# A change to a kernel

A Trainium2 kernel in raw Bass. Each change is traced through the code before it is run; then its result is given, and at the end why.

## The inputs

The reference program's inputs, by name, type and shape:

~~~text
L0_attn_x: float32 [4, 1024, 128]
L0_attn_wq: float32 [128, 128]
L0_attn_wk: float32 [128, 128]
L0_attn_wv: float32 [128, 128]
L0_attn_wo: float32 [128, 128]
L0_attn_bo: float32 [128]
L0_attn_cw1: float32 [16, 32, 1]
L0_attn_cb1: float32 [16, 32]
L0_attn_cw2: float32 [16, 32, 32]
L0_attn_cb2: float32 [16, 32]
L0_attn_cw3: float32 [16, 1, 32]
L0_attn_cb3: float32 [16, 1]
L0_ffn_router_w: float32 [8, 128]
L0_ffn_w1: float32 [8, 128, 512]
L0_ffn_b1: float32 [8, 512]
L0_ffn_w2: float32 [8, 512, 128]
L0_ffn_b2: float32 [8, 128]
L1_attn_Wqkv: float32 [384, 128]
L1_attn_Wout: float32 [128, 128]
L1_attn_alpha: float32 [16, 4]
L1_attn_beta: float32 [16, 4]
L1_ffn_Wqkv: float32 [6, 128, 3072]
L1_ffn_q_scale: float32 [6, 64]
L1_ffn_k_scale: float32 [6, 64]
L1_ffn_Wo: float32 [6, 1024, 128]
L1_ffn_ln_g: float32 [6, 128]
L1_ffn_ln_b: float32 [6, 128]
L1_ffn_W1: float32 [6, 128, 682]
L1_ffn_b1: float32 [6, 682]
L1_ffn_W2: float32 [6, 341, 128]
L1_ffn_b2: float32 [6, 128]
~~~

## The kernel

This version passes the check below. Parts that the changes do not touch are left out, as marked.

~~~python
from contextlib import ExitStack, contextmanager
import numpy as np
import concourse.bass as bass
from concourse import mybir
F32 = mybir.dt.float32
BF16 = mybir.dt.bfloat16
I32 = mybir.dt.int32
ALU = mybir.AluOpType
ACT = mybir.ActivationFunctionType
AX = mybir.AxisListType
P = 128
D = 128
BATCH = 4
SEQ = 1024
NT = BATCH * SEQ // P
TB = SEQ // P
# ... lines 17 to 19 left out
    def sem(name):
        taken.append(nc.alloc_semaphore(name=f"{prefix}_{name}"))
        return taken[-1]
# ... lines 23 to 27 left out
def layernorm_rows(nc, name, src, dst, const, residual=False, first=None, last=None, park=None):
    with ExitStack() as ctx:
        sem = ctx.enter_context(stage_semaphores(nc, name))
# ... lines 31 to 34 left out
        part = ctx.enter_context(nc.sbuf_tensor(f"{name}_part", [P, TB, D], F32))
# ... lines 36 to 81 left out
def local_attention_stage(nc, y_all, const, dram):
    H, DH, WIN = 16, 8, 7
    PAD = WIN // 2
    WH = WIN * H
    with ExitStack() as ctx:
        def sb(name, shape, dt=F32):
            return ctx.enter_context(nc.sbuf_tensor("a_" + name, shape, dt))
        sem = ctx.enter_context(stage_semaphores(nc, "a"))
        ident = const["ident"]
        w_qkv = sb("w_qkv", [P, 3, D])
# ... lines 92 to 98 left out
        qt = sb("qt", [P, SEQ])
        kt = sb("kt", [P, SEQ + 2 * PAD])
# ... lines 101 to 106 left out
        rec = sb("rec", [P, TB, H])
# ... lines 108 to 130 left out
        sc_ready, sub_ready, exp_ready, fw_ready, fw_turned, fwt_ready, spread_done, out_done, stored = (
            sem(s) for s in ("sc_ready", "sub_ready", "exp_ready", "fw_ready", "fw_turned", "fwt_ready", "spread_done", "out_done", "stored"))
# ... lines 133 to 290 left out
def experts_stage(nc, y_all, const, dram):
    E, HID = 8, 512
    CAP = max(1, int(SEQ * 2.0 / E) + 1)
    HC = HID // P
    with ExitStack() as ctx:
        def sb(name, shape, dt=F32):
            return ctx.enter_context(nc.sbuf_tensor("b_" + name, shape, dt))
        sem = ctx.enter_context(stage_semaphores(nc, "b"))
        ident = const["ident"]
        router = sb("router", [P, E])
        ones = sb("ones", [P, P])
        before = sb("before", [P, P])
# ... lines 303 to 314 left out
        count = sb("count", [P, BATCH * E])
# ... lines 316 to 326 left out
        part = sb("part", [P, TB, D])
        ph = [ctx.enter_context(nc.psum_tensor(f"b_ph{k}", [P, 512], F32)) for k in range(4)]
        py = [ctx.enter_context(nc.psum_tensor(f"b_py{k}", [P, 4, D], F32)) for k in range(2)]
        pm = [ctx.enter_context(nc.psum_tensor(f"b_pm{k}", [P, 512], F32)) for k in range(2)]
        c_in, ones_ready, xin_ready, turned, xt_ready, routed, logit_ready = (
            sem(s) for s in ("c_in", "ones_ready", "xin_ready", "turned", "xt_ready", "routed", "logit_ready"))
# ... lines 333 to 342 left out
        with nc.Block() as block:
            @block.sync
            def _(eng):
                eng.dma_start(router[:, :], dram["b_router"]).then_inc(c_in, 16)
                eng.dma_start(before[:, :], dram["b_before"]).then_inc(c_in, 16)
                def step(b, e, m, u, n):
                    eng.wait_ge(expert_used, n * 2)
                    one = bass.ds(e, 1)
# ... lines 351 to 357 left out
            def _(eng):
# ... lines 359 to 364 left out
            def _(eng):
# ... lines 366 to 373 left out
                for n in range(NT):
                    mm = eng.matmul(ph[0][:, n * E:(n + 1) * E], xt[:, n * P:(n + 1) * P], router[:, :], start=True, stop=True,
                                    skip_group_check=True)
# ... lines 377 to 405 left out
            def _(eng):
# ... lines 407 to 425 left out
            def _(eng):
# ... lines 427 to 446 left out
                rows = score[:].rearrange("p b e t -> p (b e) t")
# ... lines 448 to 465 left out
                eng.tensor_reduce(count[:, :], above[:], AX.X, ALU.add).then_inc(count_ready, 1)
# ... lines 467 to 487 left out
                def step(b, e, m, u, n):
                    eng.wait_ge(w_in[u], (n + 1) * (16 * W_DMAS))
                    for half in range(2):
                        tiles = slice(4 * half, 4 * half + 4)
                        eng.wait_ge(y_done, m * 2 + half + 1)
                        eng.tensor_tensor(part[:, tiles, :], py[half][:], b2[u][:, :].unsqueeze(1).broadcast_to((P, 4, D)), ALU.add).then_inc(part_done, 1)
                        eng.drain()
                        gate = gates[:, bass.ds(m, 1), tiles].rearrange("p a t -> p (a t)").unsqueeze(2).broadcast_to((P, 4, D))
                        eng.tensor_tensor(part[:, tiles, :], part[:, tiles, :], gate, ALU.mult)
                        eng.drain()
                        rows_out = y_all[:, bass.ds(b * TB + 4 * half, 4), :]
                        eng.tensor_tensor(rows_out, rows_out, part[:, tiles, :], ALU.add)
                        eng.drain()
                    eng.sem_inc(expert_used, 1)
                pairs(eng, step)
def fourier_attention_stage(nc, y_all, const, dram):
    H, DH = 16, 8
    GROUP = 4
    Q_PART = (0, 0, 1, 0, 1, 2)
    K_PART = (0, 1, 0, 2, 1, 0)
    ROWS = 8 * len(Q_PART)
    FEAT = 2 * ROWS
    with ExitStack() as ctx:
        def sb(name, shape, dt=F32):
            return ctx.enter_context(nc.sbuf_tensor("c_" + name, shape, dt))
        sem = ctx.enter_context(stage_semaphores(nc, "c"))
        ident = const["ident"]
        ident_b = sb("ident_b", [P, P], BF16)
        mask_q = sb("mask_q", [P, P], BF16)
        mask_k = sb("mask_k", [P, P], BF16)
        w_qkv = sb("w_qkv", [P, 3, D])
        w_out = sb("w_out", [P, D])
        place = sb("place", [12, P])
        basis = sb("basis", [12, SEQ])
        xin = sb("xin", [P, TB, D])
        xt = sb("xt", [P, SEQ])
        qf = sb("qf", [P, SEQ])
        kf = sb("kf", [P, SEQ])
        qparts = sb("qparts", [P, 3, SEQ], BF16)
# ... lines 527 to 533 stand in the diff
        negm = sb("negm", [P, GROUP * TB])
        mrest = sb("mrest", [GROUP * TB, P])
        mrow = sb("mrow", [GROUP * TB, 2, P], BF16)
        ots = sb("ots", [P, 2, 512])
        rec = sb("rec", [P, 4, GROUP])
        on = sb("on", [P, TB, D])
# ... lines 540 to 548 stand in the diff
            d = 4 * blk
            return full + [[(d, 0, 512, 0, True)], [(d + 1, 128, 384, 0, True), (d + 3, 384, 128, 384, True)],
                           [(d + 2, 256, 256, 0, True)]]
        S2 = [(blk, hh, c, k == 0) for blk in range(2) for hh in range(GROUP) for k, c in enumerate(chunks(blk))]
        N1, N2 = GROUP * len(S1), len(S2)
# ... lines 554 to 559 stand in the diff
            sem(s) for s in ("xin_ready", "turned", "xt_ready", "qkv_done", "qkv_ready", "hi_ready"))
        s1_ready, mx_done, negm_ready, m_turned, m_ready, m_out, m_in = (
            sem(s) for s in ("s1_ready", "mx_done", "negm_ready", "m_turned", "m_ready", "m_out", "m_in"))
        vg_ready, s2_ready, exp_done, pv_done, o_read, o_turned, on_ready = (
            sem(s) for s in ("vg_ready", "s2_ready", "exp_done", "pv_done", "o_read", "o_turned", "on_ready"))
# ... lines 565 to 623 stand in the diff
                    mm.then_inc(turned, 1)
                    eng.wait_ge(xt_ready, b + 1)
                    for k in range(2):
# ... lines 627 to 693 stand in the diff
                    mm.then_inc(on_turned, 1)
                    eng.wait_ge(ont_ready, b + 1)
                    for t in range(TB):
                        mm = eng.matmul(ps[:, 2 + t // 4, (t % 4) * P:(t % 4 + 1) * P], ont[:, t * P:(t + 1) * P], w_out[:, :],
# ... lines 698 to 703 stand in the diff
            def _(eng):
                eng.wait_ge(f_done, 1)
                eng.activation(kf[:, :], flat(ps[:, 0:2, :]), ACT.Copy).then_inc(f_ready, 1)
# ... lines 707 to 713 stand in the diff
                        eng.wait_ge(qkv_done, 3 * b + k + 1)
                        if k == 0:
                            eng.wait_ge(parts_ready, b + 1)
                            eng.wait_ge(out_dram_done, b * 32 + 16)
                        eng.activation(dst[:, :], flat(ps[:, 2 + 2 * k:4 + 2 * k, :]), ACT.Copy,
                                       scale=(float(DH) ** -0.5 if k == 0 else 1.0)).then_inc(qkv_ready, 1)
                        eng.drain()
# ... lines 721 to 799 stand in the diff
    FF = int(D * 4 * 2 / 3)
    FFC = [(0, 128), (128, 128), (256, FF - 256)]
    TB = SEQ // P
    TILES = LAYERS * NT
    FFO = [(2,) + FFC[2], (0,) + FFC[0], (1,) + FFC[1]]
    FB = 2 * P
    with ExitStack() as ctx:
        def sb(name, shape, dt=F32):
            return ctx.enter_context(nc.sbuf_tensor("d_" + name, shape, dt))
        sem = ctx.enter_context(stage_semaphores(nc, "d"))
        ident, neg_half = const["ident"], const["neg_half"]
        y_all = token_rows(y_store)
# ... lines 812 to 820 left out
        qk_scale_rows = sb("qk_scale_rows", [P, 2, 2, DH])
        rot = sb("rot", [P, 2, 2, 2, TB, DH])
        mask = sb("mask", [P, TB, 2 * WIN], BF16)
        ident_b = sb("ident_b", [P, P], BF16)
# ... lines 825 to 829 left out
        qk_raw = sb("qk_raw", [P, 2, HEADS, DH])
        qk_sq = sb("qk_sq", [P, 2, HEADS, DH])
# ... lines 832 to 838 left out
        qt = sb("qt", [P, 8, P])
        kt = sb("kt", [P, 8, WIN + P])
# ... lines 841 to 858 left out
        def bank(b):
            return pair[b // 2][:, b % 2, :]
        QK_AT = ((2, 0, 3, 6), (6, 4, 5, 1))
        TURN_AT = ((7, 0, 5, 4), (7, 6, 5, 7))
        V_AT = ((2, 0), (1, 4))
        SP = [pair[k][:].rearrange("p o (j c) -> p o j c", c=2 * WIN) for k in (2, 1)]
# ... lines 865 to 867 left out
        zeroed, begun, begun_act, begun_dve, ended, ended_act, ended_dve, tmp_act, tmp_dve = (
            sem(s) for s in ("zeroed", "begun", "begun_act", "begun_dve", "ended", "ended_act", "ended_dve", "tmp_act", "tmp_dve"))
        tab_in, weights_in, rot_in, rot_ready = sem("tab_in"), sem("weights_in"), sem("rot_in"), sem("rot_ready")
        passed, kcarry = sem("passed"), sem("kcarry")
# ... lines 872 to 890 left out
        def run(eng, slot, layer_start=None, half_way=None):
# ... lines 892 to 915 left out
        with nc.Block() as block:
            @block.sync
            def _(eng):
                for dst, src in ((mask, "d_mask"), (ident_b, "ident_b"), (center, "d_center"), (keep, "d_keep"), (mean_col, "d_mean_col")):
                    eng.dma_start(dst[:], dram[src]).then_inc(tab_in, 16)
                def load(layer, par):
                    one, to = bass.ds(layer, 1), bass.ds(par, 1)
# ... lines 923 to 933 left out
                def load_w2(l):
                    one = bass.ds(l, 1)
# ... lines 936 to 942 left out
                def slot(n, u, f):
                    if f:
# ... lines 945 to 950 left out
                        for w in range(4):
                            r = slice(32 * w, 32 * w + 32)
                            eng.dma_start(band[u][r, w, :, :], own_t[r, :, :]).then_inc(band_ready, 16)
                            to = band[u][32 * w - 32:32 * w, w, :, :] if w else band_prev[u][96:128, :, :]
# ... lines 955 to 991 left out
            def _(eng):
                eng.wait_ge(tab_in, 80)
                for g in range(8):
# ... lines 995 to 997 left out
                    got = bank(g % 4)
# ... lines 999 to 1194 left out
            def _(eng):
# ... lines 1196 to 1206 left out
                def slot(n, u, k, live):
                    p = u
                    a, s, f, g = live(0), live(1), live(2), live(3)
                    odd, late = u == 1 and live(5), u == 1 and live(7)
# ... lines 1211 to 1223 left out
                    def turned(c):
# ... lines 1225 to 1229 left out
                        src = bank(TURN_AT[u][c]).rearrange("p (j t) -> p j t", t=P)
# ... lines 1231 to 1307 left out
            def _(eng):
                eng.memset(ones[:, :], 1.0)
                eng.memset(xs[64:128, 0:4 * (SEQ + 1)].rearrange("p (b c) -> p b c", b=4)[:, :, 0:1], 0.0)
                for g in range(8):
                    eng.wait_ge(begun, g + 1)
                    got = bank(g % 4)
# ... lines 1314 to 1328 left out
                def slot(n, u, k, live):
# ... lines 1330 to 1352 left out
                    def rotated():
# ... lines 1354 to 1359 left out
                        heads = qk_part[1 - p][:].rearrange("p a h d -> p (a h) d")
                        eng.tensor_tensor(heads, heads, rnorm[:, :].unsqueeze(2).broadcast_to((P, 2 * HEADS, DH)),
                                          ALU.mult).then_inc(rope_ready, 1)
                    def centred():
                        eng.wait_ge(s_ready, n)
                        if g:
                            eng.wait_ge(blocks_ready, n - 2)
                        scored = SP[u].rearrange("p o j k -> p (o j) k")
                        eng.tensor_reduce(smax[:], scored, AX.X, ALU.max)
                        eng.drain()
                        eng.tensor_tensor(probs[1 - p][:], scored, smax[:, :].unsqueeze(2).broadcast_to((P, HEADS, 2 * WIN)),
                                          ALU.subtract).then_inc(sub_ready, 1)
                    if a:
                        par, i = eng.snap(parity(n)), eng.snap(n % TB)
                    def total():
# ... lines 1375 to 1379 left out
                        eng.reciprocal(prec[:], psum_row[:]).then_inc(rec_ready, 1)
                    def gated():
                        par_f = eng.snap(parity(n - 7))
                        for at, (c, lo, w) in enumerate(FFO):
# ... lines 1384 to 1386 left out
                            eng.scalar_tensor_tensor(out=hid[0:w, c, :], in0=bank(W1_AT[c])[0:w, FB:2 * FB],
                                                     scalar=b1[0:w, bass.ds(par_f, 1), c:c + 1].rearrange("p l c -> p (l c)"), in1=gate[0:w, c, :],
                                                     op0=ALU.add, op1=ALU.mult).then_inc(hid_ready, 1)
                    def second_residual():
                        par_f, at = eng.snap(parity(n - 8)), eng.snap(column(n - 8))
                        eng.wait_ge(w2_ready, k - 3)
                        for r, up in halves:
                            mm = eng.scalar_tensor_tensor(out=xs[r, bass.ds(at + up, FB)], in0=bank(W2_AT)[r, 0:FB],
                                                          scalar=b2[r, bass.ds(par_f, 1), :].rearrange("p l c -> p (l c)"),
                                                          in1=x1s[r, bass.ds(at + up, FB)], op0=ALU.add, op1=ALU.add)
                        mm.then_inc(x2_ready, 1)
                    def normalised():
# ... lines 1399 to 1401 left out
                        eng.tensor_tensor(xn[:, :], cx[:, :], bank(BC_AT)[:, 0:FB], ALU.mult)
                        eng.drain()
                        gb = ln_gb[:, bass.ds(par_f, 1), :].rearrange("p l c -> p (l c)")
                        eng.tensor_scalar(xn[:, :], xn[:, :], gb[:, 0:1], gb[:, 1:2], ALU.mult, ALU.add).then_inc(xn_ready, 1)
                    def first_residual():
                        at = eng.snap(column(n - 5))
                        eng.wait_ge(wo_ready, k - 1)
                        for r, up in halves:
                            mm = eng.tensor_tensor(x1s[r, bass.ds(at + up, FB)], xs[r, bass.ds(at + up, FB)], bank(WO_AT)[r, 0:FB], ALU.add)
                        mm.then_inc(x1_ready, 1)
                    if s:
                        rotated()
                    if u == 0:
                        if live(6):
                            eng.wait_ge(var_done, k - 2)
                            eng.tensor_scalar(var_eps[:, :], bank(VAR_AT)[:, 0:2], 1e-5, None, ALU.add).then_inc(ve_ready, 1)
                        if a:
                            cosine(0)
                        if live(8):
                            second_residual()
                        if f:
                            total()
                        if a:
# ... lines 1425 to 1434 stand in the diff
                        if f:
                            total()
                        if live(7):
                            gated()
                        if f:
                            blocks()
                        if live(5):
                            first_residual()
# ... lines 1443 to 1452 stand in the diff
                        eng.wait_ge(ended, g - 1)
                    at = (g // 2) * (SEQ + 1) + (g % 2) * 512 + 1
                    eng.tensor_copy(qk_part[g % 2][64:128].rearrange("p a h d -> p (a h d)")[:, 0:512], xs[64:128, at:at + 512]).then_inc(tmp_dve, 1)
                    if g % 2 == 1:
                        eng.wait_ge(ended, g + 1)
                        eng.tensor_copy(y_all[:, 4 * g:4 * g + 4, :], bank(1).rearrange("p (t d) -> p t d", d=D)).then_inc(ended_dve, 1)
                eng.wait_ge(ended_dve, 4)
            @block.gpsimd
            def _(eng):
                for z in (v_prev[0][:, :], v_prev[1][:, :], kt[:, :, 0:WIN], band[0][:], band[1][:]):
                    eng.memset(z, 0.0)
                eng.drain().then_inc(zeroed, 1)
                def layer_start(l):
                    eng.wait_ge(rot_ready, l + 1)
                    eng.sem_inc(passed, 1)
                def slot(n, u, k, live):
                    a, s, f = live(0), live(1), live(2)
                    even = u == 0 and live(6)
                    if even:
# ... lines 1472 to 1474 left out
                        eng.tensor_tensor(rstd_diag[:], ident[:, :].unsqueeze(1).broadcast_to((P, 2, P)), rstd[:, :].unsqueeze(2).broadcast_to((P, 2, P)),
                                          ALU.mult).then_inc(diag_ready, 1)
                    def normalise():
                        eng.wait_ge(rec_ready, n - 1)
                        eng.tensor_tensor(probs[u][:], probs[u][:], prec[:, :].unsqueeze(2).broadcast_to((P, HEADS, 2 * WIN)),
                                          ALU.mult).then_inc(pn_ready, 1)
# ... lines 1481 to 1503 left out
def build(nc, dram, out):
    with ExitStack() as ctx:
        def sb(name, shape, dt=F32):
            return ctx.enter_context(nc.sbuf_tensor(name, shape, dt))
        x_store = sb("x_all", [P, NT * D + BATCH])
        y_store = sb("y_all", [P, NT * D + BATCH])
        x_all, y_all = token_rows(x_store), token_rows(y_store)
        x_parked = nc.dram_tensor("x_parked", (P, NT * D), F32, kind="Internal").ap()
        const = {"ident": sb("ident", [P, P]), "neg_half": sb("neg_half", [P, 64])}
        made = ctx.enter_context(nc.semaphore("made"))
        with nc.Block() as block:
            @block.sync
            def _(eng):
                eng.dma_start(const["ident"][:, :], dram["ident"]).then_inc(made, 16)
                eng.wait_ge(made, 16)
            @block.gpsimd
            def _(eng):
# ... lines 1521 to 1533 left out
def tables():
# ... lines 1535 to 1546 left out
    for which, s in enumerate((scale, np.float32(1.0) / scale)):
# ... lines 1548 to 1569 left out
    parts = []
    for _ in range(3):
# ... lines 1572 to 1579 left out
def kernel(**inputs):
# ... lines 1581 to 1604 left out
    place = np.zeros((3, 4, 16, 2, 4), np.float32)
# ... lines 1606 to 1613 left out
    dram, ins = {}, {}
    for name in used:
        a = np.ascontiguousarray(arrays[name])
        ins["in_" + name] = a
        dram[name] = nc.dram_tensor("in_" + name, a.shape, mybir.dt.from_np(a.dtype), kind="ExternalInput").ap()
# ... lines 1619 to 1621 left out
~~~

## The check

Each version is built for the chip and then run in the instruction-level simulator with its race detector on. The run must end, and the outputs must be finite and agree with the reference within bounds. A version can fail by a data race, a semaphore race, a deadlock, NaN or inf, wrong values, a read of memory that it has not written, or a refusal by the build. The simulator fills memory that was never written with NaN and refuses most reads of bytes that still belong to an earlier tile.

## Change 1, to the kernel above

~~~diff
--- before.py
+++ after.py
@@ -527,7 +527,7 @@
         kparts = sb("kparts", [P, 3, SEQ], BF16)
         qp = sb("qp", [FEAT + 2, H, SEQ], BF16)
         kp = sb("kp", [FEAT + 2, H, SEQ], BF16)
-        ve = sb("ve", [P, TB, H, DH + 1])
+        ve = sb("ve", [P, 2, TB, H, DH + 1])
         vg = sb("vg", [P, TB, GROUP, 32])
         pt = [sb(f"pt{k}", [P, 512]) for k in range(4)]
         mx = sb("mx", [P, GROUP, TB, 2])
@@ -540,9 +540,10 @@
         ont = sb("ont", [P, SEQ])
         ps = ctx.enter_context(nc.psum_tensor("c_ps", [P, 8, 512], F32))
         S1B, S2B, OB, MB = (0, 1), (2, 3, 4, 5), 6, 7
-        q_dram = nc.dram_tensor("c_q_scratch", (3, P, SEQ), BF16, kind="Internal").ap()
+        q_dram = nc.dram_tensor("c_q_scratch", (BATCH, 3, P, SEQ), BF16, kind="Internal").ap()
         m_dram = nc.dram_tensor("c_m_scratch", (2, GROUP * TB, P), BF16, kind="Internal").ap()
-        k_dram = nc.dram_tensor("c_k_scratch", (3, P, SEQ), BF16, kind="Internal").ap()
+        k_dram = nc.dram_tensor("c_k_scratch", (BATCH, 3, P, SEQ), BF16, kind="Internal").ap()
+        f_dram = nc.dram_tensor("c_f_scratch", (3, P, SEQ), BF16, kind="Internal").ap()
         S1 = [(qt, k0, min(512, (qt + 1) * P - k0), (qt + 1) * P - k0 <= 512) for qt in range(TB) for k0 in range(0, (qt + 1) * P, 512)]
         def chunks(blk):
             full = [[(kt, 0, 512, 0, False)] for kt in range(4 * blk)]
@@ -554,6 +555,8 @@
         HALF = sum(1 for s in S2 if s[0] == 0)
         LAG = 2
         assert N1 % 2 == 0 and N2 % 4 == 0
+        NG = H // GROUP
+        first_in, passed = sem("first_in"), sem("passed")
         c_in, zeroed, f_done, f_ready, parts_ready, out_dram_done, placed = (
             sem(s) for s in ("c_in", "zeroed", "f_done", "f_ready", "parts_ready", "out_dram_done", "placed"))
         xin_ready, turned, xt_ready, qkv_done, qkv_ready, hi_ready = (
@@ -565,59 +568,106 @@
         on_turned, ont_ready, out_done, batch_done = (
             sem(s) for s in ("on_turned", "ont_ready", "out_done", "batch_done"))
         PARTS = len(Q_PART)
-        def groups(eng, b, body):
-            NG = H // GROUP
-            body(None, b * NG - 1, True)
+        PLACED = 16 * 2 * PARTS
+        def batches(eng, prepare, body, finish):
+            prepare(0)
+            body(None, 0, -1, True)
+            with eng.Fori(0, BATCH - 1) as b:
+                prepare(b + 1)
+                with eng.Fori(0, NG) as g:
+                    body(g, b, b * NG + g, True)
+                finish(b)
             with eng.Fori(0, NG - 1) as g:
-                body(g, b * NG + g, True)
-            body(NG - 1, b * NG + NG - 1, False)
+                body(g, BATCH - 1, (BATCH - 1) * NG + g, True)
+            body(NG - 1, BATCH - 1, BATCH * NG - 1, False)
+            finish(BATCH - 1)
         with nc.Block() as block:
             @block.sync
             def _(eng):
-                for dst, src in ((ident_b, "ident_b"), (mask_q, "c_mask_q"), (mask_k, "c_mask_k"), (w_qkv, "c_w_qkv"),
-                                 (w_out, "c_w_out"), (place, "c_place"), (basis, "c_basis")):
+                for dst, src in ((place, "c_place"), (basis, "c_basis"), (w_qkv, "c_w_qkv")):
+                    eng.dma_start(dst[:], dram[src]).then_inc(first_in, 16)
+                for dst, src in ((ident_b, "ident_b"), (mask_q, "c_mask_q"), (mask_k, "c_mask_k"), (w_out, "c_w_out")):
                     eng.dma_start(dst[:], dram[src]).then_inc(c_in, 16)
                 for r in range(PARTS):
                     eng.dma_start(qp[ROWS + 8 * r:ROWS + 8 * r + 8, :, :],
                                   dram["c_query_basis"][Q_PART[r]].unsqueeze(1).broadcast_to((8, H, SEQ))).then_inc(c_in, 16)
                 eng.dma_start(kp[FEAT:FEAT + 2, :, :], dram["c_ones"]).then_inc(c_in, 16)
                 eng.wait_ge(parts_ready, 1)
-                eng.dma_start(k_dram.rearrange("r p t -> p r t"), kparts[:]).then_inc(out_dram_done, 16)
+                eng.dma_start(f_dram.rearrange("r p t -> p r t"), kparts[:]).then_inc(out_dram_done, 16)
                 eng.wait_ge(out_dram_done, 16)
                 for r in range(PARTS):
                     eng.dma_start(kp[ROWS + 8 * r:ROWS + 8 * r + 8, :, :],
-                                  k_dram[K_PART[r]].rearrange("(h d) t -> d h t", d=DH)).then_inc(placed, 16)
+                                  f_dram[K_PART[r]].rearrange("(h d) t -> d h t", d=DH)).then_inc(placed, 16)
                 eng.wait_ge(placed, 16 * PARTS)
-                with eng.Fori(0, BATCH) as b:
+                def one(x, b):
+                    return x[bass.ds(b, 1)].rearrange("l r p t -> (l r) p t")
+                def keep_parts(b):
                     eng.wait_ge(parts_ready, b + 2)
-                    eng.wait_ge(out_done, b)
-                    eng.dma_start(q_dram.rearrange("r p t -> p r t"), qparts[:]).then_inc(out_dram_done, 16)
-                    eng.dma_start(k_dram.rearrange("r p t -> p r t"), kparts[:]).then_inc(out_dram_done, 16)
-                    eng.wait_ge(out_dram_done, b * 32 + 48)
+                    eng.dma_start(one(q_dram, b).rearrange("r p t -> p r t"), qparts[:]).then_inc(out_dram_done, 16)
+                    eng.dma_start(one(k_dram, b).rearrange("r p t -> p r t"), kparts[:]).then_inc(out_dram_done, 16)
+                def place_parts(b, g, heads=GROUP):
                     for r in range(PARTS):
-                        eng.dma_start(qp[8 * r:8 * r + 8, :, :], q_dram[Q_PART[r]].rearrange("(h d) t -> d h t", d=DH)).then_inc(placed, 16)
-                        eng.dma_start(kp[8 * r:8 * r + 8, :, :], k_dram[K_PART[r]].rearrange("(h d) t -> d h t", d=DH)).then_inc(placed, 16)
-                    with eng.Fori(0, H // GROUP) as g:
-                        eng.wait_ge(m_ready, b * (H // GROUP) + g + 1)
-                        eng.dma_start(m_dram.rearrange("r k q -> k r q"), mrow[:]).then_inc(m_out, 16)
-                        eng.wait_ge(m_out, (b * (H // GROUP) + g + 1) * 16)
-                        eng.dma_start(qp[FEAT:FEAT + 2, bass.ds(g * GROUP, GROUP), :],
-                                      m_dram.rearrange("r (h t) q -> r h (t q)", h=GROUP)).then_inc(m_in, 16)
-                eng.wait_ge(m_in, 16 * BATCH * (H // GROUP))
-            CONSTS = 7 + PARTS + 1
+                        for to, src, part in ((qp, q_dram, Q_PART[r]), (kp, k_dram, K_PART[r])):
+                            rows = src[bass.ds(b, 1), part, :, :].rearrange("l p t -> (l p) t").rearrange("(h d) t -> d h t", d=DH)
+                            eng.dma_start(to[8 * r:8 * r + 8, bass.ds(g * GROUP, GROUP), :],
+                                          rows[:, bass.ds(g * GROUP, GROUP), :]).then_inc(placed, 16)
+                def place_maxima(g, G):
+                    eng.wait_ge(m_ready, G + 1)
+                    eng.dma_start(m_dram.rearrange("r k q -> k r q"), mrow[:]).then_inc(m_out, 16)
+                    eng.wait_ge(m_out, (G + 1) * 16)
+                    eng.dma_start(qp[FEAT:FEAT + 2, bass.ds(g * GROUP, GROUP), :],
+                                  m_dram.rearrange("r (h t) q -> r h (t q)", h=GROUP)).then_inc(m_in, 16)
+                eng.sem_inc(passed, 1)
+                keep_parts(0)
+                eng.wait_ge(out_dram_done, 48)
+                for g in range(NG):
+                    place_parts(0, g)
+                place_maxima(0, 0)
+                with eng.Fori(0, BATCH - 1) as b:
+                    keep_parts(b + 1)
+                    with eng.Fori(1, NG) as g:
+                        place_maxima(g, b * NG + g)
+                        eng.wait_ge(out_dram_done, b * 32 + 80)
+                        eng.sem_inc(passed, 1)
+                        eng.wait_ge(s2_ready, (b * NG + g) * N2)
+                        place_parts(b + 1, g - 1)
+                    place_maxima(0, b * NG + NG)
+                    eng.wait_ge(s2_ready, (b * NG + NG) * N2)
+                    place_parts(b + 1, NG - 1)
+                with eng.Fori(1, NG) as g:
+                    place_maxima(g, (BATCH - 1) * NG + g)
+                eng.wait_ge(m_in, 16 * BATCH * NG)
+                eng.wait_ge(placed, 16 * PARTS + PLACED * BATCH * NG)
+            CONSTS = 4 + PARTS + 1
             @block.gpsimd
             def _(eng):
                 eng.memset(vg[:], 0.0)
                 eng.memset(ve[:], 1.0)
                 eng.drain().then_inc(zeroed, 1)
+                def split(parts, full, count):
+                    eng.wait_ge(hi_ready, count)
+                    for k in (1, 2):
+                        eng.tensor_tensor(full[:, :], full[:, :], parts[:, k - 1, :], ALU.subtract)
+                        eng.drain()
+                        eng.tensor_copy(parts[:, k, :], full[:, :])
+                        eng.drain()
+                def prepare(b):
+                    split(qparts, qf, 2 * b + 2)
+                    split(kparts, kf, 2 * b + 3)
+                    eng.sem_inc(parts_ready, 1)
+                split(kparts, kf, 1)
+                eng.sem_inc(parts_ready, 1)
+                prepare(0)
+                with eng.Fori(1, BATCH) as b:
+                    prepare(b)
             @block.tensor
             def _(eng):
-                eng.wait_ge(c_in, 16 * CONSTS)
+                eng.wait_ge(first_in, 48)
                 for s in range(2):
                     mm = eng.matmul(ps[:, s, :], place[:, :], basis[:, s * 512:(s + 1) * 512], start=True, stop=True)
                 mm.then_inc(f_done, 1)
                 eng.wait_ge(f_ready, 1)
-                with eng.Fori(0, BATCH) as b:
+                def prepare(b):
                     eng.wait_ge(xin_ready, b + 1)
                     for t in range(TB):
                         mm = eng.transpose(ps[:, t // 4, (t % 4) * P:(t % 4 + 1) * P], xin[:, t, :], ident[:, :])
@@ -627,67 +677,74 @@
                         for s in range(2):
                             mm = eng.matmul(ps[:, 2 + 2 * k + s, :], w_qkv[:, k, :], xt[:, s * 512:(s + 1) * 512], start=True, stop=True)
                         mm.then_inc(qkv_done, 1)
+                    if not isinstance(b, int):
+                        eng.wait_ge(m_ready, b * NG - NG + 1)
                     for t in range(TB):
                         mm = eng.matmul(ps[:, 6 + t // 4, (t % 4) * P:(t % 4 + 1) * P], xt[:, t * P:(t + 1) * P], w_qkv[:, 2, :],
                                         start=True, stop=True, skip_group_check=True)
                     mm.then_inc(qkv_done, 1)
                     eng.wait_ge(qkv_ready, 3 * b + 3)
-                    eng.wait_ge(placed, (b + 1) * (16 * 2 * PARTS) + 16 * PARTS)
-                    def body(g, G, maxima):
-                        live = g is not None
-                        for c in range(max(N1 if maxima else 0, N2 + LAG if live else 0)):
-                            if maxima and c < N1:
-                                hh, (qt, k0, nk, diag) = c // len(S1), S1[c % len(S1)]
-                                head = (0 if g is None else (g + 1) * GROUP) + hh
-                                bank = S1B[c % 2]
-                                if c >= 2:
-                                    eng.wait_ge(mx_done, (G + 1) * N1 + c - 1)
+                    eng.sem_inc(passed, 1)
+                    if isinstance(b, int):
+                        eng.wait_ge(c_in, 16 * CONSTS)
+                def body(g, b, G, maxima):
+                    live = g is not None
+                    if maxima:
+                        eng.wait_ge(placed, (G + 2) * PLACED + 16 * PARTS)
+                        eng.sem_inc(passed, 1)
+                    for c in range(max(N1 if maxima else 0, N2 + LAG if live else 0)):
+                        if maxima and c < N1:
+                            hh, (qt, k0, nk, diag) = c // len(S1), S1[c % len(S1)]
+                            head = (0 if g is None else ((g + 1) % NG) * GROUP) + hh
+                            bank = S1B[c % 2]
+                            if c >= 2:
+                                eng.wait_ge(mx_done, (G + 1) * N1 + c - 1)
+                            if diag:
+                                eng.matmul(ps[:, bank, nk - P:nk], ident_b[:, :], mask_q[:, :], start=True, stop=False, skip_group_check=True)
+                            eng.matmul(ps[:, bank, 0:nk], qp[0:FEAT, bass.ds(head, 1), qt * P:(qt + 1) * P].rearrange("p a q -> p (a q)"),
+                                       kp[0:FEAT, bass.ds(head, 1), k0:k0 + nk].rearrange("p a q -> p (a q)"),
+                                       start=not diag, stop=True, skip_group_check=True).then_inc(s1_ready, 1)
+                        if live and c < N2:
+                            blk, hh, segs, _ = S2[c]
+                            bank = S2B[c % 4]
+                            if c == 0:
+                                eng.wait_ge(m_in, (G + 1) * 16)
+                            if c >= 4:
+                                eng.wait_ge(exp_done, G * N2 + c - 3)
+                            for k, (kt, q0, nq, col, diag) in enumerate(segs):
                                 if diag:
-                                    eng.matmul(ps[:, bank, nk - P:nk], ident_b[:, :], mask_q[:, :], start=True, stop=False, skip_group_check=True)
-                                eng.matmul(ps[:, bank, 0:nk], qp[0:FEAT, bass.ds(head, 1), qt * P:(qt + 1) * P].rearrange("p a q -> p (a q)"),
-                                           kp[0:FEAT, bass.ds(head, 1), k0:k0 + nk].rearrange("p a q -> p (a q)"),
-                                           start=not diag, stop=True, skip_group_check=True).then_inc(s1_ready, 1)
-                            if live and c < N2:
-                                blk, hh, segs, _ = S2[c]
-                                bank = S2B[c % 4]
-                                if c == 0:
-                                    eng.wait_ge(m_in, (G + 1) * 16)
-                                if c >= 4:
-                                    eng.wait_ge(exp_done, G * N2 + c - 3)
-                                for k, (kt, q0, nq, col, diag) in enumerate(segs):
-                                    if diag:
-                                        eng.matmul(ps[:, bank, col:col + P], ident_b[:, :], mask_k[:, :], start=(k == 0), stop=False, skip_group_check=True)
-                                    head = bass.ds(g * GROUP + hh, 1)
-                                    mm = eng.matmul(ps[:, bank, col:col + nq], kp[:, head, kt * P:(kt + 1) * P].rearrange("p a q -> p (a q)"),
-                                                    qp[:, head, blk * 512 + q0:blk * 512 + q0 + nq].rearrange("p a q -> p (a q)"),
-                                                    start=not diag, stop=True, skip_group_check=True)
-                                mm.then_inc(s2_ready, 1)
-                            if live and c >= LAG and c - LAG < N2:
-                                j = c - LAG
-                                blk, hh, segs, opens = S2[j]
-                                eng.wait_ge(exp_done, G * N2 + j + 1)
-                                if j == 0:
-                                    eng.wait_ge(vg_ready, G + 1)
-                                if j == HALF:
-                                    eng.wait_ge(o_read, 2 * G + 1)
-                                for k, (kt, q0, nq, col, diag) in enumerate(segs):
-                                    mm = eng.matmul(ps[32 * hh:32 * hh + 32, OB, q0:q0 + nq], vg[:, kt, hh, :], pt[j % 4][:, col:col + nq],
-                                                    start=(opens and k == 0), stop=True, skip_group_check=True, tile_position=(0, 32 * hh))
-                                mm.then_inc(pv_done, 1)
+                                    eng.matmul(ps[:, bank, col:col + P], ident_b[:, :], mask_k[:, :], start=(k == 0), stop=False, skip_group_check=True)
+                                head = bass.ds(g * GROUP + hh, 1)
+                                mm = eng.matmul(ps[:, bank, col:col + nq], kp[:, head, kt * P:(kt + 1) * P].rearrange("p a q -> p (a q)"),
+                                                qp[:, head, blk * 512 + q0:blk * 512 + q0 + nq].rearrange("p a q -> p (a q)"),
+                                                start=not diag, stop=True, skip_group_check=True)
+                            mm.then_inc(s2_ready, 1)
+                        if live and c >= LAG and c - LAG < N2:
+                            j = c - LAG
+                            blk, hh, segs, opens = S2[j]
+                            eng.wait_ge(exp_done, G * N2 + j + 1)
+                            if j == 0:
+                                eng.wait_ge(vg_ready, G + 1)
+                            if j == HALF:
+                                eng.wait_ge(o_read, 2 * G + 1)
+                            for k, (kt, q0, nq, col, diag) in enumerate(segs):
+                                mm = eng.matmul(ps[32 * hh:32 * hh + 32, OB, q0:q0 + nq], vg[:, kt, hh, :], pt[j % 4][:, col:col + nq],
+                                                start=(opens and k == 0), stop=True, skip_group_check=True, tile_position=(0, 32 * hh))
+                            mm.then_inc(pv_done, 1)
+                    if live:
+                        for blk in range(2):
+                            eng.wait_ge(o_read, 2 * G + blk + 1)
+                            if blk:
+                                eng.wait_ge(on_ready, 2 * G + 1)
+                            for t in range(4):
+                                mm = eng.transpose(ps[:, MB, t * P:(t + 1) * P], ots[:, blk, t * P:(t + 1) * P], ident[:, :])
+                            mm.then_inc(o_turned, 1)
+                    if maxima:
+                        eng.wait_ge(negm_ready, G + 2)
                         if live:
-                            for blk in range(2):
-                                eng.wait_ge(o_read, 2 * G + blk + 1)
-                                if blk:
-                                    eng.wait_ge(on_ready, 2 * G + 1)
-                                for t in range(4):
-                                    mm = eng.transpose(ps[:, MB, t * P:(t + 1) * P], ots[:, blk, t * P:(t + 1) * P], ident[:, :])
-                                mm.then_inc(o_turned, 1)
-                        if maxima:
-                            eng.wait_ge(negm_ready, G + 2)
-                            if live:
-                                eng.wait_ge(on_ready, 2 * G + 2)
-                            eng.transpose(ps[0:GROUP * TB, MB, 0:P], negm[:, :], ident[:, :]).then_inc(m_turned, 1)
-                    groups(eng, b, body)
+                            eng.wait_ge(on_ready, 2 * G + 2)
+                        eng.transpose(ps[0:GROUP * TB, MB, 0:P], negm[:, :], ident[:, :]).then_inc(m_turned, 1)
+                def finish(b):
                     eng.wait_ge(on_ready, (b + 1) * 8)
                     for t in range(TB):
                         mm = eng.transpose(ps[:, t // 4, (t % 4) * P:(t % 4 + 1) * P], on[:, t, :], ident[:, :])
@@ -698,6 +755,7 @@
                                         start=True, stop=True, skip_group_check=True)
                     mm.then_inc(out_done, 1)
                     eng.wait_ge(batch_done, b + 1)
+                batches(eng, prepare, body, finish)
             def flat(x):
                 return x.rearrange("p a b -> p (a b)")
             @block.scalar
@@ -707,7 +765,7 @@
                 eng.drain()
                 eng.activation(kparts[:, 0, :], kf[:, :], ACT.Copy).then_inc(hi_ready, 1)
                 eng.wait_ge(zeroed, 1)
-                with eng.Fori(0, BATCH) as b:
+                def prepare(b):
                     eng.wait_ge(turned, b + 1)
                     eng.activation(xt[:, :], flat(ps[:, 0:2, :]), ACT.Copy).then_inc(xt_ready, 1)
                     for k, (dst, parts) in enumerate(((qf, qparts), (kf, kparts))):
@@ -721,79 +779,72 @@
                         eng.activation(parts[:, 0, :], dst[:, :], ACT.Copy).then_inc(hi_ready, 1)
                     eng.wait_ge(qkv_done, 3 * b + 3)
                     for s in range(2):
-                        eng.activation(ve[:, 4 * s:4 * s + 4, :, 0:DH].rearrange("p t h d -> p (t h) d"),
-                                       ps[:, 6 + s, :].rearrange("p (t d) -> p t d", d=DH), ACT.Copy)
+                        to = ve[:, bass.ds(b % 2, 1), 4 * s:4 * s + 4, :, 0:DH].rearrange("p l t h d -> p (l t h) d")
+                        eng.activation(to, ps[:, 6 + s, :].rearrange("p (t d) -> p t d", d=DH), ACT.Copy)
                     eng.drain().then_inc(qkv_ready, 1)
-                    def body(g, G, maxima):
-                        if g is not None:
-                            eng.wait_ge(pv_done, G * N2)
-                            eng.activation(vg[:, :, :, 0:DH + 1].rearrange("p t h d -> p t h d"),
-                                           ve[:, :, bass.ds(g * GROUP, GROUP), :], ACT.Copy).then_inc(vg_ready, 1)
-                            for c in range(N2):
-                                width = sum(s[2] for s in S2[c][2])
-                                eng.wait_ge(s2_ready, G * N2 + c + 1)
-                                if c >= 4:
-                                    eng.wait_ge(pv_done, G * N2 + c - 3)
-                                eng.activation(pt[c % 4][:, 0:width], ps[:, S2B[c % 4], 0:width], ACT.Exp).then_inc(exp_done, 1)
-                    groups(eng, b, body)
+                def body(g, b, G, maxima):
+                    if g is not None:
+                        eng.wait_ge(pv_done, G * N2)
+                        eng.activation(vg[:, :, :, 0:DH + 1].rearrange("p t h d -> p t h d"),
+                                       ve[:, bass.ds(b % 2, 1), :, bass.ds(g * GROUP, GROUP), :].rearrange("p l t h d -> p (l t) h d"), ACT.Copy).then_inc(vg_ready, 1)
+                        for c in range(N2):
+                            width = sum(s[2] for s in S2[c][2])
+                            eng.wait_ge(s2_ready, G * N2 + c + 1)
+                            if c >= 4:
+                                eng.wait_ge(pv_done, G * N2 + c - 3)
+                            eng.activation(pt[c % 4][:, 0:width], ps[:, S2B[c % 4], 0:width], ACT.Exp).then_inc(exp_done, 1)
+                def finish(b):
                     eng.wait_ge(on_turned, b + 1)
                     eng.activation(ont[:, :], flat(ps[:, 0:2, :]), ACT.Copy).then_inc(ont_ready, 1)
+                batches(eng, prepare, body, finish)
             @block.vector
             def _(eng):
-                def split(parts, full, count):
-                    eng.wait_ge(hi_ready, count)
-                    for k in (1, 2):
-                        eng.tensor_tensor(full[:, :], full[:, :], parts[:, k - 1, :], ALU.subtract)
-                        eng.drain()
-                        eng.tensor_copy(parts[:, k, :], full[:, :])
-                        eng.drain()
-                split(kparts, kf, 1)
-                eng.sem_inc(parts_ready, 1)
-                with eng.Fori(0, BATCH) as b:
+                def prepare(b):
                     rows = y_all[:, bass.ds(b * TB, TB), :]
+                    if not isinstance(b, int):
+                        eng.wait_ge(turned, b)
                     eng.tensor_copy(xin[:], rows).then_inc(xin_ready, 1)
-                    split(qparts, qf, 2 * b + 2)
-                    split(kparts, kf, 2 * b + 3)
-                    eng.sem_inc(parts_ready, 1)
-                    def body(g, G, maxima):
-                        live = g is not None
-                        for c in range(max(N1 if maxima else 0, N2 + LAG if live else 0)):
-                            if maxima and c < N1:
-                                hh, (qt, k0, nk, diag) = c // len(S1), S1[c % len(S1)]
-                                eng.wait_ge(s1_ready, (G + 1) * N1 + c + 1)
-                                eng.tensor_reduce(mx[:, hh, qt, k0 // 512:k0 // 512 + 1], ps[:, S1B[c % 2], 0:nk], AX.X, ALU.max).then_inc(mx_done, 1)
-                            if live and c in (HALF + LAG - 1, N2 + LAG - 1):
-                                blk = int(c > HALF + LAG)
-                                eng.wait_ge(pv_done, G * N2 + (HALF, N2)[blk])
-                                eng.tensor_copy(ots[:, blk, :], ps[:, OB, :]).then_inc(o_read, 1)
+                def body(g, b, G, maxima):
+                    live = g is not None
+                    for c in range(max(N1 if maxima else 0, N2 + LAG if live else 0)):
+                        if maxima and c < N1:
+                            hh, (qt, k0, nk, diag) = c // len(S1), S1[c % len(S1)]
+                            eng.wait_ge(s1_ready, (G + 1) * N1 + c + 1)
+                            eng.tensor_reduce(mx[:, hh, qt, k0 // 512:k0 // 512 + 1], ps[:, S1B[c % 2], 0:nk], AX.X, ALU.max).then_inc(mx_done, 1)
+                        if live and c in (HALF + LAG - 1, N2 + LAG - 1):
+                            blk = int(c > HALF + LAG)
+                            eng.wait_ge(pv_done, G * N2 + (HALF, N2)[blk])
+                            eng.tensor_copy(ots[:, blk, :], ps[:, OB, :]).then_inc(o_read, 1)
+                    if live:
+                        for blk in range(2):
+                            eng.wait_ge(o_turned, 2 * G + blk + 1)
+                            got = ps[:, MB, :].rearrange("p (t h d) -> p t h d", t=4, d=32)
+                            eng.reciprocal(rec[:], got[:, :, :, DH])
+                            eng.drain()
+                            eng.tensor_tensor(on[:, 4 * blk:4 * blk + 4, bass.ds(g * GROUP * DH, GROUP * DH)].rearrange("p t (h d) -> p t h d", d=DH),
+                                              got[:, :, :, 0:DH], rec[:].unsqueeze(3).broadcast_to((P, 4, GROUP, DH)), ALU.mult)
+                            eng.drain().then_inc(on_ready, 1)
+                    if maxima:
+                        eng.drain()
+                        late = mx[:, :, 4:TB, :]
+                        eng.tensor_tensor(late[:, :, :, 0], late[:, :, :, 0], late[:, :, :, 1], ALU.max)
+                        eng.drain()
+                        eng.tensor_scalar(negm[:, :].rearrange("p (h t) -> p h t", t=TB), mx[:, :, :, 0], -1.0, None, ALU.mult).then_inc(negm_ready, 1)
+                        eng.wait_ge(m_turned, G + 2)
+                        turned_m = ps[0:GROUP * TB, MB, 0:P]
                         if live:
-                            for blk in range(2):
-                                eng.wait_ge(o_turned, 2 * G + blk + 1)
-                                got = ps[:, MB, :].rearrange("p (t h d) -> p t h d", t=4, d=32)
-                                eng.reciprocal(rec[:], got[:, :, :, DH])
-                                eng.drain()
-                                eng.tensor_tensor(on[:, 4 * blk:4 * blk + 4, bass.ds(g * GROUP * DH, GROUP * DH)].rearrange("p t (h d) -> p t h d", d=DH),
-                                                  got[:, :, :, 0:DH], rec[:].unsqueeze(3).broadcast_to((P, 4, GROUP, DH)), ALU.mult)
-                                eng.drain().then_inc(on_ready, 1)
-                        if maxima:
-                            eng.drain()
-                            late = mx[:, :, 4:TB, :]
-                            eng.tensor_tensor(late[:, :, :, 0], late[:, :, :, 0], late[:, :, :, 1], ALU.max)
-                            eng.drain()
-                            eng.tensor_scalar(negm[:, :].rearrange("p (h t) -> p h t", t=TB), mx[:, :, :, 0], -1.0, None, ALU.mult).then_inc(negm_ready, 1)
-                            eng.wait_ge(m_turned, G + 2)
-                            turned_m = ps[0:GROUP * TB, MB, 0:P]
-                            if live:
-                                eng.wait_ge(m_in, (G + 1) * 16)
-                            eng.tensor_copy(mrow[:, 0, :], turned_m)
-                            eng.drain()
-                            eng.tensor_tensor(mrest[:, :], turned_m, mrow[:, 0, :], ALU.subtract)
-                            eng.drain()
-                            eng.tensor_copy(mrow[:, 1, :], mrest[:, :]).then_inc(m_ready, 1)
-                    groups(eng, b, body)
+                            eng.wait_ge(m_in, (G + 1) * 16)
+                        eng.tensor_copy(mrow[:, 0, :], turned_m)
+                        eng.drain()
+                        eng.tensor_tensor(mrest[:, :], turned_m, mrow[:, 0, :], ALU.subtract)
+                        eng.drain()
+                        eng.tensor_copy(mrow[:, 1, :], mrest[:, :]).then_inc(m_ready, 1)
+                def finish(b):
+                    rows = y_all[:, bass.ds(b * TB, TB), :]
                     eng.wait_ge(out_done, b + 1)
                     eng.tensor_scalar(rows, ps[:, 2:4, :].rearrange("p a (t d) -> p (a t) d", d=D), 1.0, None, ALU.mult)
                     eng.drain().then_inc(batch_done, 1)
+                batches(eng, prepare, body, finish)
 def local_transformer_stage(nc, y_store, x_store, const, dram, x_parked):
     LAYERS, HEADS, DH, WIN = 6, 16, 64, 32
     INNER = HEADS * DH
@@ -1425,10 +1476,10 @@
                             squares()
                         if live(6):
                             normalised()
+                        if s:
+                            centred()
                         if a:
                             cosine(1).then_inc(cos_done, 1)
-                        if s:
-                            centred()
                         if f:
                             blocks()
                     else:
@@ -1443,10 +1494,10 @@
                         if a:
                             squares()
                             cosine(0)
+                        if s:
+                            centred()
                         if a:
                             cosine(1).then_inc(cos_done, 1)
-                        if s:
-                            centred()
                 run(eng, slot, layer_start, tables)
                 for g in range(8):
                     if g >= 2:
~~~

### Trace

1. The hunks in order.
- `ve` gains an axis of 2. `q_dram` and `k_dram` gain a BATCH axis, and `f_dram` is new.
- `NG`, `first_in` and `passed` are new. `groups` becomes `batches`, which prepares batch b+1 before the bodies of batch b.
- Sync: constants are split over `first_in` and `c_in`. `keep_parts`, `place_parts` (one head group each) and `place_maxima` are new. Semaphores: `out_dram_done`, `placed`, `m_out`, `m_in`, and a wait on `s2_ready`.
- GpSimd takes over `split`.
- PE: `prepare`, `body` and `finish`, with `placed` waited per group and `m_ready` waited before banks 6 and 7. The `finish` call goes through `batches`.
- ACT: `ve` is indexed by `b % 2`.
- DVE: `xin` is written after `turned`, and `split` is gone.
- Local stage: `centred` comes before `cosine(1)` in both slot parities.

2. Space. `ve` goes from 4608 to 9216 bytes per partition. Adding the stage: `qp` and `kp` 65536, both stores 32800, the two constants 768, and the remaining buffers about 71400. That is near 170500 of roughly 212992 bytes. It fits.

3. Operand forms. `src[bass.ds(b, 1), part, :, :]` merges an axis of size 1 with p. The passing line `gates[:, bass.ds(m, 1), tiles].rearrange("p a t -> p (a t)")` already merges such an axis with a non-matching stride. GpSimd `split` touches only SBUF (`qf`, `qparts`, `kf`, `kparts`), so its ban on PSUM is not met. Each of its steps is followed by `eng.drain()`. Legal.

4. Are `qparts` and `kparts` overwritten too early? ACT for batch B waits `parts_ready` B+1 and `out_dram_done` 32B+16. For B=1 that is 48: the `f_dram` copy plus both `keep_parts(0)` copies. For B=2 it is 80, which includes `keep_parts(1)`. A later batch's copies cannot contribute: `keep_parts(1)` needs `parts_ready` 3, hence ACT past its wait for 48. Every one of these waits asks for all increments that can have been issued. Closed.

5. PSUM on PE. `prepare(1)` writes banks 0 and 1 after body(None), which waited `negm_ready` 1; DVE's reductions precede that. Banks 2 to 5 were last read by ACT's Exp, and PE has waited `exp_done` for every chunk. Bank 7 is read by DVE for `mrow`; the wait `b * NG - NG + 1` is 1 for batch 1 and 5 for batch 2, matching `m_ready` after G=-1 and G=3. Bank 6 was released by `o_read`. In `finish`, `batch_done` guards banks 2 and 3 and `ont_ready` guards 0 and 1. Closed.

6. `ve` and `xin`. ACT writes `ve` half (b+1)%2 and reads half b%2 in the bodies; both are on ACT, with a drain before `qkv_ready`. The old reader of a half is a `vg` copy two batches earlier on the same queue, long finished before PE supplied the data. `xin` for batch 1 waits `turned` 1, the transposes of batch 0. Closed.

7. Deadlock in the fourier stage. Sync at loop b first runs `keep_parts(b + 1)`, needing `prepare(b+1)` on PE, ACT and GpSimd. Before it, PE needs body G=4b-1: `placed` (4b+1)·PLACED, from `place_parts(b, 0)` at g=1 of the earlier loop, and `m_in` 16·4b, from `place_maxima(3, 4b-1)`. Both are issued earlier. At g=1 of loop 0, `place_maxima(1, 1)` waits `m_ready` 2, after body G=0, which needs only 2·PLACED. Last trip: G=14 needs 16·PLACED, and 16 groups are issued in all. No cycle.

8. `mrow`, `m_dram` and the last rows of `qp`. DVE waits `m_in` (G+1)·16 before writing `mrow`, and `m_ready` follows, so the next `m_dram` write is after the previous read. Each `m_out` wait counts everything issued. Closed.

9. Overwriting `qp` and `kp`. `place_parts(b + 1, g - 1)` waits `s2_ready` (4b+g)·N2, all second-pass matmuls of that head group. The first-pass matmuls of the group are earlier on PE. Closed on the write-after-read side.

10. Read-after-write on `qp` and `kp` rests on `placed`. PARTS is 6, so PLACED is 16·2·6 = 192, and the function part contributes 96, fully waited by Sync. Then `for g in range(NG): place_parts(0, g)` issues 48 DMAs, total 768, all on `placed`, with no wait between groups. PE in body(None) waits `(G + 2) * PLACED + 16 * PARTS` with G=-1: 192+96 = 288. Can the 192 come from DMAs other than group 0's twelve? The Trainium skill's DMA page says completion is not FIFO per issuing engine, and warns that two DMAs in flight on one semaphore let a later one's early engine completions fill the count.

11. Shape test of that claim. Each copy has 8 partitions outermost on its SBUF side and 8 for d on the DRAM side, so by that page's rule k is at most 8. On HWDGE the sequencer writes the remaining 16-k at once, here 8 per DMA. The 48 copies can post 48·8 = 384 before any data lands, more than the 192 awaited. So 288 can be reached while rows of group 0 are still in flight, and `eng.matmul(... qp[0:FEAT, bass.ds(head, 1), ...` reads them.

12. Could another wait cover it? Before this one PE waits `c_in` and `qkv_ready`, neither ordered after those copies. Sync's `place_maxima(0, 0)` comes afterwards and itself depends on these matmuls. The first full wait on `placed` is Sync's last line. Nothing covers it.

13. Later trips. G=0 asks for 2 groups with 4 issued. Before G=1 asks for 3, `place_parts(1, 0)` may also be issued, since `s2_ready` N2 is reached; 5 are outstanding or done. G=3 asks for 5 while 6 or 7 may be issued. Only near G=14 does the count equal all issues. The old code waited `(b + 1) * (16 * 2 * PARTS) + 16 * PARTS`, with the next batch's copies held behind `out_done`, so its count was full.

14. `passed` is incremented by Sync and PE, but no printed line waits on the fourier stage's `passed`. It cannot produce a bad wait.

15. Local stage reorder. `centred` waits `s_ready` n; whether PE or ACT needs `cos_done` of this slot before producing it is in lines left out. The drain inside `centred` separates `smax` from its use as before. No fault is visible.

16. Forecast. Queue cycles, banks, space and operand forms close. The per-group wait on `placed` can be satisfied by increments of other groups' copies, on the very first body and on most later ones. The unordered matmul read of `qp` and `kp` is the same fault seen as data. The wait itself is the first defect, so a semaphore race is expected; the remaining doubt is whether the simulator treats one queue's copies as finishing in order.

Verdict before the run: it fails with a semaphore race (chance of passing: 27 in 100).

### Result

The version failed with a semaphore race.

~~~text
SemaphoreRace: PE (I-2460) waits for semaphore $109 c_placed >= 288, which can be met by SP (I-2094) (incremented it to 16), SP (I-2095) (incremented it to 32), SP (I-2096) (incremented it to 48), SP (I-2097) (incremented it to 64), SP (I-2098) (incremented it to 80), SP (I-2099) (incremented it to 96), SP (I-2106) (incremented it to 112), SP (I-2107) (incremented it to 128), SP (I-2108) (incremented it to 144), SP (I-2109) (incremented it to 160), SP (I-2110) (incremented it to 176), SP (I-2111) (incremented it to 192), SP (I-2112) (incremented it to 208), SP (I-2113) (incremented it to 224), SP (I-2114) (incremented it to 240), SP (I-2115) (incremented it to 256), SP (I-2116) (incremented it to 272), SP (I-2117) (incremented it to 288) and also by SP (I-2094) (incremented it to 16), SP (I-2095) (incremented it to 32), SP (I-2096) (incremented it to 48), SP (I-2097) (incremented it to 6
~~~

## Trying a fix

Steps 10 and 11 found it. PE's `c_placed >= 288` counts 96 function increments plus `PLACED` 192; the cut message lists SP DMAs from several groups. Each `place_parts` call must first await every earlier group on `placed`; placing that wait inside the helper covers all three callers.

~~~diff
--- before.py
+++ after.py
@@ -607,4 +607,5 @@
                     eng.dma_start(one(k_dram, b).rearrange("r p t -> p r t"), kparts[:]).then_inc(out_dram_done, 16)
                 def place_parts(b, g, heads=GROUP):
+                    eng.wait_ge(placed, (b * NG + g) * PLACED + 16 * PARTS)
                     for r in range(PARTS):
                         for to, src, part in ((qp, q_dram, Q_PART[r]), (kp, k_dram, K_PART[r])):
~~~

Group n's copies now start only after all 96 + 192n earlier increments, so later increments are ordered after those that PE counted. Sync waits only for its own issued copies, which adds no cycle. The totals and buffers stay unchanged. Remaining risks are an extra register expression inside the nested loops and a second fault hidden behind this early failure, likeliest in the reordered local stage, whose waits are partly left out. Chance of passing: 76 in 100.

The patched version passed the check.

The pass confirms that holding each group behind all earlier increments makes the waits on `placed` unambiguous; the patched version was not run on a chip. It cures the fault, giving up overlap between successive groups' copies. "the cut message lists SP DMAs from several groups" is false: its printed part names only the function copies and group 0's twelve. The register-expression risk did not materialise; no run tested the `centred` hunk alone.

## Why change 1 failed

The rule that decides is about a wait for at least a count of DMA increments: an increment that it did not count must be ordered after the wait, or after the increments that it counted. It is the checker's own rule, and the Trainium skill's DMA page gives the same hazard for copies in flight on one semaphore.

The earlier kernel was protected by a full count: PE waited for the whole batch's copies, with later copies held behind `eng.wait_ge(out_done, b)`.

A chip could be harmed too: these HWDGE copies span 8 partitions, so 8 of each 16 increments come at once, and matmuls could read `qp` and `kp` rows not yet landed.

The trace in hindsight. The forecast was right, and steps 10 and 11 decided it.

Step 12 is false in "The first full wait on `placed` is Sync's last line". After those 48 copies the PE's wait at G=14 asks for 16·192+96 = 3168, the same total, and it comes earlier, since Sync first waits for `m_in` 256, which needs that body.

Step 5 is false in "Banks 2 to 5 were last read by ACT's Exp". Before `prepare(1)` no Exp has run: their last readers are ACT's copies in `prepare(0)`, covered by `qkv_ready`. Before the later ones, banks 2 and 3 were last read by DVE in `finish`, covered by `batch_done`. "Bank 6 was released by `o_read`" is likewise false before `prepare(1)`: no `o_read` has been posted by then, and the bank's last reader is ACT's `ve` copy in `prepare(0)`, covered by `qkv_ready`. The step's conclusion stands.

Step 15 rested on left-out lines; the patched version passes with the reorder kept. The result settles step 16's doubt for this wait: the checker does not take the increments of one queue's copies in flight on one semaphore as coming in order. Step 7's claim of no deadlock was not tested by the first failure; the patched version, which keeps that order of waits and adds one on Sync, ran to its end.

To carry over. When a change splits one full-count DMA wait into partial counts, check for each threshold how many copies on that semaphore may already be issued; if more than the threshold counts, and the extra ones are not ordered after the counted ones or after the wait, the wait does not identify its own copies.
